# A change to a kernel

A Trainium2 kernel in raw Bass. Each change is traced through the code before it is run; then its result is given, and at the end why.

## The inputs

From the reference program:

~~~python
kernel_name = 'mk_seq_postln_d1_jaxref_r8_0b10b1'
~~~

The reference program's inputs, by name, type and shape:

~~~text
L0_attn_x: float32 [4, 1024, 128]
L0_attn_W_qkv: float32 [128, 3072]
L0_attn_W_f: float32 [64, 64]
L0_attn_b_f: float32 [64]
L0_attn_W_out: float32 [1024, 128]
L0_attn_b_out: float32 [128]
L0_ffn_W_exp: float32 [128, 512]
L0_ffn_b_exp: float32 [512]
L0_ffn_up_weights: float32 [9, 256, 2, 2]
L0_ffn_up_bias: float32 [512]
L0_ffn_down_weights: float32 [9, 256, 2, 2]
L0_ffn_W_con: float32 [512, 128]
L0_ffn_b_con: float32 [128]
L0_ffn_down_bias: float32 [128]
~~~

## The kernel

This version passes the check below. Parts that the changes do not touch are left out, as marked.

~~~python
import concourse.bass as bass
from concourse import mybir
from contextlib import ExitStack
def postln_linear_attention_butterfly_ffn_kernel(
    nc: bass.Bass,
    x: bass.AP,
    W_qkv: bass.AP,
    W_f: bass.AP,
    b_f: bass.AP,
    W_out: bass.AP,
    b_out: bass.AP,
    W_exp: bass.AP,
# ... lines 13 to 20 left out
):
# ... lines 22 to 25 left out
    BATCH, N, C = x.shape
    D = W_f.shape[0]
    HD = W_out.shape[0]
    HID = W_exp.shape[1]
    STAGES = up_weights.shape[0]
    PAIRS = HD // 128
    TILES = N // 128
    CH = 512
    CHUNKS = N // CH
    STEPS = CHUNKS * PAIRS
    QUADS = CH // 128
    QT = CH // 4
    HT = HID // 128
# ... lines 39 to 42 left out
    FIRST = TILES // 2
# ... lines 44 to 47 left out
    KRING = 3
    NRING = 4
    RC = 2
    XBUF = 4
    X1BUF = 4
    SLOTS = 43
    LAST = BATCH * CHUNKS - 1
    HALF = CH // 2
    def k_tiles(s):
        if s < FIRST:
            return [2 * s, 2 * s + 1]
        return [s + FIRST] if s + FIRST < ALLT else []
# ... lines 60 to 73 left out
    KX_SLOT = {TILES * b + FIRST + 1: b for b in range(BATCH)}
# ... lines 75 to 92 left out
    for n in range(ALLCH - 4):
        at = ATTN_LAST[n] + 3
        for i in range(HT):
            UPS[at + i] = [HT * n + i]
        DOWN_SLOT[at + HT] = n
        Y_SLOT[at + HT + 1] = n
    for n, ups, down, back in [(4, [33, 34, 35, 35], 36, 37), (5, [37, 37, 38, 38], 39, 42),
                               (6, [42, 42, 42, 42], None, None)]:
        for i in range(HT):
            UPS.setdefault(ups[i], []).append(HT * n + i)
        if n < LAST - 1:
# ... lines 104 to 116 stand in the diff
    ring_of = {}
    for s in range(SLOTS):
        order = []
        order += [("k", kt, 0) for kt in k_tiles(s)[:1]]
        if s in NORM_SLOT:
            order.append(("norm", NORM_SLOT[s]))
        order += [("q", i) for i in q_steps(s)[:1]]
        order += [("k", kt, 1) for kt in k_tiles(s)[:1]]
        order += [("k", kt, half) for kt in k_tiles(s)[1:] for half in range(2)]
        order += [("q", i) for i in q_steps(s)[1:]]
        if s in LATE_NORM_SLOT:
            order.append(("norm", LATE_NORM_SLOT[s]))
        order += [("up", f) for f in UPS.get(s, [])]
        for use in order:
# ... lines 131 to 140 stand in the diff
    ring_use = {n: use for use, n in ring_of.items()}
# ... lines 142 to 147 stand in the diff
            order.append(("ksum", KSUM_SLOT[s]))
        if s in ATT_T_SLOT:
            order.append(("attn", ATT_T_SLOT[s]))
        if s in MAPS_SLOT:
            order.append(("maps", *MAPS_SLOT[s]))
        if s == BIAS_T_SLOT:
# ... lines 154 to 159 stand in the diff
            order.append(("x1", X1T_SLOT[s]))
        for use in order:
            desk_of[use] = len(desk_of)
    for use in [("x1", LAST, 0), ("y", LAST, 0)]:
        desk_of[use] = len(desk_of)
# ... lines 165 to 175 left out
    with ctx:
# ... lines 177 to 180 left out
        def sem(name):
            return ctx.enter_context(nc.semaphore(name))
        wq_h = sb("wq_h", [128, HD], fp32r)
        wq_l = sb("wq_l", [128, HD], fp32r)
        wk_h = sb("wk_h", [128, HD], fp32r)
        wk_l = sb("wk_l", [128, HD], fp32r)
        vo = sb("vo", [128, 2 * PAIRS, 128])
# ... lines 188 to 195 left out
        bf_row = sb("bf_row", [128, D])
        bf_h = sb("bf_h", [128, D], fp32r)
        bf_rows = sb("bf_rows", [128, CH], fp32r)
        ones_r = sb("ones_r", [128, 128], fp32r)
        bf_minus = sb("bf_minus", [128, D])
        bf_times = sb("bf_times", [128, 1])
        x_part = sb("x_part", [128, BATCH, CHUNKS])
# ... lines 203 to 214 left out
        k_total = sb("k_total", [128, HD])
# ... lines 216 to 242 left out
        bias_rows = sb("bias_rows", [HT, 128])
        rows = sb("rows", [128, LOCAL * 256])
        coef_rows = rows[0:HT, :].rearrange("p (s n) -> p s n", s=LOCAL)
# ... lines 246 to 251 left out
        wcon_raw = qn[:, 0, :].rearrange("p (a c) -> p a c", a=HT)
        x1_flat = x1[:, :, :, :].rearrange("p r t c -> p (r t c)")
        coef_dn = [x1_flat[:, 2 * i * HID:2 * (i + 1) * HID] for i in range(2)]
        hid_flat = hid[:, :, :].rearrange("p r c -> p (r c)")
        coef_up = [hid_flat[:, 2 * i * HID:2 * (i + 1) * HID] for i in range(2)]
# ... lines 257 to 263 stand in the diff
        attn_ps = pb("attn_ps")
        kx_both = ctx.enter_context(nc.psum_tensor("kx_ps", [128, 2 * CH], fp32))
        kx_ps = [kx_both[:, 0:CH], kx_both[:, CH:2 * CH]]
        desk = pb("desk")
# ... lines 268 to 273 left out
        s_bfc = sem("bf_col_loaded")
        s_bias = sem("biases_loaded")
        s_xs = [sem(f"xs_{b}_loaded") for b in range(BATCH)]
        s_xs0 = sem("first_half_of_xs_0_loaded")
        s_wffn = sem("ffn_weights_loaded")
        s_yb = sem("up_bias_loaded")
        s_ccol = sem("bias_coefs_loaded")
        s_br = sem("bias_rows_butterfly")
# ... lines 282 to 287 left out
        s_bfz = sem("bf_rows_zeroed")
        s_bfh = sem("bf_hi")
        s_bfl = sem("bf_lo")
        s_wT = sem("wT_transposed")
        s_wTa = sem("wT_copied_act")
        s_wTd = sem("wT_copied_dve")
# ... lines 294 to 301 stand in the diff
        s_made = sem("ring_bank_made")
        s_taken = sem("ring_bank_taken")
        s_ktaken = sem("ring_bank_of_bare_k_taken")
        s_bfm = sem("bf_minus_done")
        s_xpart = sem("x_half_summed")
        s_xsum = sem("x_summed")
        s_dmade = sem("desk_made")
        s_dtaken = sem("desk_taken")
# ... lines 310 to 319 left out
        s_ks = sem("k_summed")
        s_kxt = sem("kx_half_added")
# ... lines 322 to 339 left out
        s_up = sem("up_butterfly")
        s_ub = sem("up_bias_butterfly")
        s_dn = sem("down_butterfly")
# ... lines 343 to 355 left out
        def k_summed(eng, b, t):
            eng.wait_ge(s_ks, b * (TILES - 1) + max(t, 1))
# ... lines 358 to 371 left out
        def _(sp):
            def column(dst, src):
                sp.dma_start(dst, src.rearrange("(p o) -> p o", o=1)).then_inc(s_bias, 16)
            def weights(part, done):
                cols = slice(part * HD, (part + 1) * HD)
                sp.dma_start(wqkv_raw[:, cols], W_qkv[:, cols]).then_inc(done, 16)
            def load_x(b, chunks, done):
                dst = xs[b][:, :, :].rearrange("p (h t) c -> p h t c", h=CHUNKS)
                sp.dma_start(dst[:, chunks, :, :], xs_view[b, :, chunks, :, :]).then_inc(done, 16)
            load_x(0, slice(0, 1), s_xs0)
            for half in range(2):
                cols = slice(HD + half * CH, HD + (half + 1) * CH)
# ... lines 384 to 400 left out
            def load_down(n):
                if n >= 2:
                    sp.wait_ge(s_dn, 3 * n - 4)
                row = down_weights[STAGES - 1 - n, :, :, :].rearrange("(o k) i j -> o (k i j)", o=1)
                sp.dma_start(coef_dn[n % 2], row.to_broadcast([128, 2 * HID])).then_inc(s_cd[n % 2], 16)
# ... lines 406 to 414 left out
            for st in range(LOCAL, STAGES):
                sp.dma_start(coef_cols[:, st - LOCAL, :, :],
                             up_weights[st, :, :, :].rearrange("(m p) i j -> p m (i j)", p=128)).then_inc(s_ccol, 16)
# ... lines 418 to 420 left out
            def spread(n):
                sp.wait_ge(s_r, n + 1)
                for j in range(4):
                    sp.dma_start(recip_rows[n, :, j * QT:(j + 1) * QT], recip[32 * j:32 * j + 2 * PAIRS, :])\
                        .then_inc(s_rst, 16)
                sp.wait_ge(s_rst, 64 * (n + 1))
                rows = recip_rows[n, :, :].rearrange("(o p h) t -> h o p t", o=1, h=2)
                for i in range(PAIRS // RC):
                    if n:
                        sp.wait_ge(s_qn, PAIRS * (n - 1) + RC * (i + 1))
                    for h in range(2):
                        sp.dma_start(recips[h * D:(h + 1) * D, i, :, :],
                                     rows[h, :, i * RC:(i + 1) * RC, :].to_broadcast([D, RC, CH]))\
                            .then_inc(s_rc[i], 16)
            def store_out(n):
                sp.wait_ge(s_yo, n + 1)
# ... lines 437 to 456 stand in the diff
                    store_out(n - 4)
                if n < ALLCH:
                    spread(n)
                if n == 1:
                    sp.wait_ge(s_br, 3 * LOCAL)
                    for dst, src in [(bout_row, b_out), (bdn_row, down_bias), (bcon_row, b_con)]:
                        sp.dma_start(dst, src.rearrange("(o n) -> o n", o=1).to_broadcast([128, C])).then_inc(s_rows, 16)
# ... lines 464 to 470 left out
        def _(pool):
# ... lines 472 to 490 left out
            def up_step(n):
                lo = 1 << n
# ... lines 493 to 495 left out
                if n:
                    pool.wait_ge(s_up, 3 * n)
                for f in range(2):
                    g.tensor_tensor(term_up[f].rearrange("p (hi j lo) -> p hi j lo", j=2, lo=lo), w[:, :, :, :, f],
                                    yv[:, :, f:f + 1, :].to_broadcast([128, HID // 2 // lo, 2, lo]),
                                    ALU.mult).then_inc(s_up, 1)
                pool.wait_ge(s_up, 3 * n + 2)
                g.tensor_tensor(y_up[:, :], term_up[0], term_up[1], ALU.add).then_inc(s_up, 1)
            def with_bias(n, tiles, done):
# ... lines 505 to 508 left out
                bias = bdn_row.rearrange("p (o c) -> p o c", o=1).to_broadcast([128, tiles.stop - tiles.start, C])
                g.tensor_tensor(y[:, n % 2, tiles, :], x1[:, n % X1BUF, tiles, :], bias, ALU.add).then_inc(s_pre, 1)
            def rstd_of(i, n):
                pool.wait_ge(s_ve[i], n + 1)
                g.tensor_tensor(rstd[i][:, :], var_eps[i][:, :], minus_half[:, :].to_broadcast([128, QUADS]),
                                ALU.pow).then_inc(s_rs[i], 1)
                if n in BY_ACT[i]:
                    pool.wait_ge(s_rs[i], n + 1)
# ... lines 517 to 525 stand in the diff
                    g.tensor_tensor(wup_l[:, :], y_up[:, :], wup_h[:, :].bitcast(fp32), ALU.subtract).then_inc(s_wul, 1)
                if s == WEIGHTS_SLOT:
                    pool.wait_ge(s_rows, 48)
                    g.tensor_tensor(bdn_row, bdn_row, bcon_row, ALU.add).then_inc(s_brow, 1)
# ... lines 530 to 535 left out
                if s == NO_KEYS + 2:
                    pool.wait_ge(s_kxt, 2 * TILES * BATCH)
                    last = xs[(BATCH - 1) % XBUF][:, (CHUNKS - 1) * QUADS:CHUNKS * QUADS, :]
                    g.tensor_tensor(last, last, bout_row.rearrange("p (o c) -> p o c", o=1)
                                    .to_broadcast([128, QUADS, C]), ALU.add).then_inc(s_xb, 1)
# ... lines 541 to 554 left out
        def _(pe):
            t_ = nc.tensor
            def product(dst, pairs, start, stop):
                for n, (lhsT, rhs) in enumerate(pairs):
                    last = t_.matmul(dst, lhsT, rhs, start=start and n == 0, stop=stop and n == len(pairs) - 1)
# ... lines 560 to 563 left out
            def transpose_tiles(dst, src):
                for i in range(QUADS):
                    last = t_.transpose(dst[:, i * 128:(i + 1) * 128], src(i), ident[:, :])
                return last
            def take_desk(use):
                if desk_of[use]:
                    pe.wait_ge(s_dtaken, desk_of[use])
# ... lines 571 to 573 left out
            def take_half(use):
                if use not in spare_of:
                    pe.wait_ge(s_dtaken, desk_of[use])
                elif spare_of[use]:
                    pe.wait_ge(s_staken, spare_of[use])
                else:
                    pe.wait_ge(s_dn, 3 * STAGES)
# ... lines 581 to 583 left out
            def fold_wf(grp, dst):
                for i in range(4):
                    col = (grp * 4 + i) * 128
                    last = t_.matmul(dst[:, i * 128:(i + 1) * 128], wT[:, col:col + 128], wf_diag[:, :],
                                     start=True, stop=True)
                last.then_inc(s_fold, 1)
            def fold_vo(n, dst):
                for i in range(2):
                    pair = 2 * n + i
# ... lines 593 to 599 stand in the diff
                    pe.wait_ge(s_xTh, CHUNKS * b + t // QUADS + 1)
                    if b:
                        pe.wait_ge(*half_taken(("x", b, t // QUADS)))
                    else:
                        pe.wait_ge(s_xTl, t // QUADS + 1)
                take_ring(("k", kt, half))
# ... lines 606 to 617 stand in the diff
                b, c, p = i // STEPS, i % STEPS // PAIRS, i % PAIRS
                take_ring(("q", i))
                cols = slice(c * CH, (c + 1) * CH)
                split(bank(("q", i))[:, :], (wq_h[:, p * 128:(p + 1) * 128], wq_l[:, p * 128:(p + 1) * 128]),
                      (xT_h[:, b % 2, cols], xT_l[:, b % 2, cols])).then_inc(s_made, 1)
            def add_kx(kt):
                b, t = kt // TILES, kt % TILES
                if t == 0:
                    pe.wait_ge(s_xs[b], 16)
                    if b:
# ... lines 628 to 633 stand in the diff
                              start=t == 0, stop=t == TILES - 1).then_inc(s_kxt, 1)
            def ksum(b):
                take_desk(("ksum", b))
                if b == 0:
                    pe.wait_ge(s_const, 3)
                k_summed(pe, b, TILES - 1)
                for p in range(PAIRS):
                    last = t_.matmul(desk[:, p:p + 1], k_total[:, p * 128:(p + 1) * 128], ones[:, :],
                                     start=True, stop=True)
                last.then_inc(s_dmade, 1)
            def norm(n):
                take_ring(("norm", n))
                pe.wait_ge(s_dtaken, desk_of["ksum", n // CHUNKS] + 1)
                emptied(pe, ("q", PAIRS * n + PAIRS - 1))
                dst = bank(("norm", n))
                for p in range(PAIRS):
                    for j in range(4):
                        last = t_.matmul(dst[32 * j:32 * j + 32, 0:QT], ksum_cols[:, p, :],
                                         q[:, (PAIRS * n + p) % QRING, j * QT:(j + 1) * QT],
                                         start=p == 0, stop=p == PAIRS - 1)
                last.then_inc(s_made, 1)
# ... lines 655 to 663 stand in the diff
                        last = t_.matmul(desk[h * D:(h + 1) * D, n * 128:(n + 1) * 128],
                                         kx[:, (2 * p + h) * D:(2 * p + h + 1) * D], vo[:, 2 * p + h, :],
                                         start=True, stop=True)
                last.then_inc(s_dmade, 1)
            def add_attn(a):
                b, c, p = a // STEPS, a % STEPS // PAIRS, a % PAIRS
                if c == 0 and p % (PAIRS // 2) == 0:
                    pe.wait_ge(s_dtaken, desk_of["maps", b, p // (PAIRS // 2)] + 1)
                if a == 0:
                    pe.wait_ge(s_dn, 3 * PS_LAST)
                elif p == 0:
                    pe.wait_ge(s_atc, a // PAIRS)
                if a >= BATCH * STEPS - PAIRS:
                    pe.wait_ge(s_qn, a + 1)
                    for i in range(QUADS):
                        tok = slice(i * 128, (i + 1) * 128)
                        last = t_.matmul(attn_ps[:, tok], qn[:, a % NRING, tok], m_whole[:, p, :],
                                         start=p == 0 and i == 0, stop=p == PAIRS - 1 and i == QUADS - 1)
                    last.then_inc(s_at, 1)
# ... lines 683 to 706 left out
            def up_tile(f):
# ... lines 708 to 714 left out
                cols = slice(i * 128, (i + 1) * 128)
                split(bank(("up", f))[:, :], (wup_h[:, cols], wup_l[:, cols]),
                      (x1T_h[:, :], x1T_l[:, :])).then_inc(s_made, 1)
            def down_group(n, i, dst):
                for j in range(HT):
# ... lines 720 to 722 left out
                    last = t_.matmul(dst, hid[:, j, i * 128:(i + 1) * 128], wdn[:, j, :],
# ... lines 724 to 729 left out
            def down(n):
                take_down(n)
                for i in range(QUADS):
                    last = down_group(n, i, spare_ps[:, i * 128:(i + 1) * 128])
# ... lines 734 to 754 left out
            for s in range(SLOTS):
# ... lines 756 to 799 left out
                if s in V_SLOT:
                    take_desk(("v", V_SLOT[s]))
                    transpose_weights(4 + V_SLOT[s], desk).then_inc(s_dmade, 1)
                for kt in kx_tiles(s)[1:]:
                    add_kx(kt)
                if s == WCON_SLOT:
                    take_desk(("wcon",))
                    pe.wait_ge(s_wffn, 32)
                    transpose_tiles(desk, lambda i: wcon_raw[:, i, :]).then_inc(s_dmade, 1)
# ... lines 809 to 815 left out
                for f in UPS.get(s, []):
                    up_tile(f)
                if s == BIAS_T_SLOT:
# ... lines 819 to 833 stand in the diff
                    transpose_x1(X1T_SLOT[s])
            def transpose_x1_half(g):
                use = ("x1", LAST, g)
                if g == 0:
                    take_desk(use)
                pe.wait_ge(s_x1, LAST + 1 + g)
                for i in range(2):
                    last = t_.transpose(half_bank(use)[:, i * 128:(i + 1) * 128], x1[:, LAST % X1BUF, 2 * g + i, :],
                                        ident[:, :])
                last.then_inc(half_made(use)[0], 1)
            def up_half(g):
                for i in range(HT):
# ... lines 846 to 849 left out
                    cols = slice(i * 128, (i + 1) * 128)
# ... lines 851 to 853 left out
            def down_before_last(i):
                down_group(LAST - 1, i, spare_ps[:, i * 128:(i + 1) * 128]).then_inc(s_dgrp, 1)
# ... lines 856 to 864 left out
            for g in range(2):
                use = ("y", LAST, g)
                pe.wait_ge(*half_taken(("x1", LAST, g)))
                for i in range(2):
                    last = down_group(LAST, 2 * g + i, half_bank(use)[:, i * 128:(i + 1) * 128])
                last.then_inc(half_made(use)[0], 1)
        @block.scalar
        def _(act):
            a_ = nc.scalar
# ... lines 874 to 878 left out
            def hi(dst, src, done):
                a_.activation(dst, src, ACT.Copy).then_inc(done, 1)
            def k_relu(kt, half):
                act.wait_ge(s_made, ring_of["k", kt, half] + 1)
                if half == 0 and kt >= KRING:
                    act.wait_ge(s_kxt, 2 * (kt - KRING) + 2)
                    k_summed(act, (kt - KRING) // TILES, (kt - KRING) % TILES)
                a_.activation(k[kt % KRING][:, half * CH:(half + 1) * CH], bank(("k", kt, half))[:, :],
                              ACT.Relu).then_inc(s_taken, 1)
# ... lines 888 to 900 left out
            def kx_copy(b):
                act.wait_ge(s_kxt, 2 * TILES * (b + 1))
                if b:
                    act.wait_ge(s_dmade, desk_of["maps", b - 1, 1] + 1)
                a_.activation(kx[:, :], kx_both[:, :], ACT.Copy).then_inc(s_kxc, 1)
            def m_hi(b, half):
                act.wait_ge(s_dmade, desk_of["maps", b, half] + 1)
# ... lines 908 to 910 left out
                if STEPS * b >= WHOLE:
                    a_.activation(m_whole[:, pairs, :].rearrange("p a c -> p (a c)"), desk[:, :], ACT.Copy)\
                        .then_inc(s_dtaken, 1)
                    return
                hi(m_h[:, pairs, :].rearrange("p a c -> p (a c)"), desk[:, :], s_mh)
            def xT_hi(b, c):
# ... lines 917 to 919 left out
                hi(xT_h[:, b % 2, c * CH:(c + 1) * CH], half_bank(("x", b, c))[:, :], s_xTh)
            def norm_eps(n):
                act.wait_ge(s_made, ring_of["norm", n] + 1)
                if n:
                    act.wait_ge(s_rst, 64 * n)
# ... lines 925 to 930 stand in the diff
            def x1T_hi(n):
                act.wait_ge(s_dmade, desk_of["x1", n] + 1)
                if n:
                    act.wait_ge(s_made, ring_of["up", HT * n - 1] + 1)
                hi(x1T_h[:, :], desk[:, :], s_x1h)
            def layer_norm_apply(i, n, dst, done):
                act.wait_ge(s_of[i], BY_ACT[i].index(n) + 1)
                for t in range(QUADS):
                    ins = a_.activation(dst[:, t, :], dst[:, t, :], ACT.Identity, bias=offset[i][:, t:t + 1],
                                        scale=rstd[i][:, t:t + 1])
                ins.then_inc(done, 1)
            def gelu(f):
# ... lines 943 to 946 left out
                a_.activation(hid[:, i, :], bank(("up", f))[:, :], ACT.Gelu, bias=bup_col[:, i:i + 1])\
                    .then_inc(s_taken, 1)
            act.wait_ge(s_xp, 1)
            hi(xT_h[:, 0, 0:CH], kx_ps[0], s_xTh)
            act.wait_ge(s_wT, 1)
            a_.activation(wT[:, 2 * CH:3 * CH], ring[0][:, :], ACT.Copy).then_inc(s_wTa, 1)
# ... lines 953 to 971 stand in the diff
                if s >= NO_KEYS:
                    for i in q_steps(s):
# ... lines 974 to 977 left out
                    qn_hi(a)
                if s < NO_KEYS:
# ... lines 980 to 986 stand in the diff
                if s <= APPLY_END and s - 1 in ATT_T_SLOT:
                    layer_norm_apply(0, ATT_T_SLOT[s - 1], x1[:, ATT_T_SLOT[s - 1] % X1BUF, :, :], s_x1)
                if s <= APPLY_END and s - 1 in Y_SLOT:
                    layer_norm_apply(1, Y_SLOT[s - 1], y[:, Y_SLOT[s - 1] % 2, :, :], s_yo)
# ... lines 991 to 1007 stand in the diff
                                  ACT.Copy).then_inc(s_dtaken, 1)
                if s < NO_KEYS:
# ... lines 1010 to 1013 left out
                for f in UPS.get(s, []):
                    if f == 0:
                        act.wait_ge(s_bc, 1)
# ... lines 1017 to 1032 stand in the diff
                if s in X1T_SLOT:
                    x1T_hi(X1T_SLOT[s])
            halves = [slice(g * HALF, (g + 1) * HALF) for g in range(2)]
            act.wait_ge(s_made, ring_of["up", HT * LAST - 1] + 1)
            for g, tok in enumerate(halves):
                act.wait_ge(*half_made(("x1", LAST, g)))
                hi(x1T_h[:, tok], half_bank(("x1", LAST, g))[:, 0:HALF], s_x1h)
# ... lines 1040 to 1048 left out
        def _(dve):
            v = nc.vector
            def lo(dst, src, high, done):
                v.tensor_tensor(dst, src, high.bitcast(fp32), ALU.subtract).then_inc(done, 1)
            def down_step(n):
                lo = 1 << (STAGES - 1 - n)
                w = coef_dn[n % 2].rearrange("p (hi lo j f) -> p hi j f lo", lo=lo, j=2, f=2)
                yv = (spare_ps if n > PS_STEP else y_dn_first)[:, :].rearrange("p (hi j lo) -> p hi j lo", j=2, lo=lo)
# ... lines 1057 to 1063 stand in the diff
                else:
                    dve.wait_ge(s_dtaken, desk_of["wcon",] + 1)
                for j in range(2):
                    v.tensor_tensor(terms[j].rearrange("p (hi f lo) -> p hi f lo", f=2, lo=lo), w[:, :, j, :, :],
                                    yv[:, :, j:j + 1, :].to_broadcast([128, HID // 2 // lo, 2, lo]),
# ... lines 1069 to 1090 stand in the diff
                dve.wait_ge(s_dtaken, desk_of["bias",] + 1)
                for n in range(STAGES - LOCAL):
                    if n:
                        dve.wait_ge(s_ub, 3)
                    for f in range(2):
# ... lines 1096 to 1103 left out
                        v.tensor_tensor(out, w, yf.to_broadcast([128, 2, 2]), ALU.mult).then_inc(s_ub, 1)
                    dve.wait_ge(s_ub, 3 * n + 2)
                    v.memset(scratch[:, :], 0.0)
                    v.tensor_tensor(y_bias[:, :], term_bias[:, 0, :], term_bias[:, 1, :], ALU.add).then_inc(s_ub, 1)
# ... lines 1108 to 1127 stand in the diff
                                       ALU.mult, ALU.add).then_inc(s_kxc, 1)
# ... lines 1129 to 1134 stand in the diff
                    v.tensor_tensor(k_total[:, :], k[(kt - 1) % KRING][:, :], k[kt % KRING][:, :],
                                    ALU.add).then_inc(s_ks, 1)
                else:
                    k_summed(dve, b, t - 1)
                    v.tensor_tensor(k_total[:, :], k_total[:, :], k[kt % KRING][:, :], ALU.add).then_inc(s_ks, 1)
            def ksum_mask(b):
# ... lines 1141 to 1147 stand in the diff
                                           ALU.add, ALU.mult).then_inc(s_dtaken, 1)
                    return
                v.tensor_tensor(ksum_cols[:, :, :], head_mask[:, :, :],
                                desk[:, 0:PAIRS].rearrange("p (a o) -> p a o", o=1).to_broadcast([128, PAIRS, 32]),
                                ALU.mult).then_inc(s_dtaken, 1)
# ... lines 1153 to 1186 left out
            def layer_norm_end(i, n, dst, done):
                dve.wait_ge(s_rs[i], n + 1)
                for t in range(QUADS):
                    ins = v.tensor_scalar(dst[:, t, :], dst[:, t, :], mean_var[i][:, t, 0:1], rstd[i][:, t:t + 1],
                                          ALU.subtract, ALU.mult)
                ins.then_inc(done, 1)
            def add_x(n):
                b, c = n // CHUNKS, n % CHUNKS
                dve.wait_ge(s_dmade, desk_of["attn", n] + 1)
                if n >= X1BUF:
                    dve.wait_ge(s_pre, n - X1BUF + 1)
                v.tensor_tensor(x1[:, n % X1BUF, :, :], desk[:, :].rearrange("p (t c) -> p t c", t=QUADS),
                                xs[b % XBUF][:, c * QUADS:(c + 1) * QUADS, :], ALU.add).then_inc(s_dtaken, 1)
                dve.wait_ge(s_dtaken, desk_of["attn", n] + 1)
                layer_norm(0, n, x1[:, n % X1BUF, :, :])
            def residual(n):
# ... lines 1203 to 1207 left out
                v.tensor_tensor(y[:, n % 2, :, :], spare_ps[:, :].rearrange("p (t c) -> p t c", t=QUADS),
                                y[:, n % 2, :, :], ALU.add).then_inc(s_staken, 1)
                dve.wait_ge(*half_taken(("down", n)))
                layer_norm(1, n, y[:, n % 2, :, :])
# ... lines 1212 to 1218 stand in the diff
            def x1T_lo(n):
                dve.wait_ge(s_x1h, n + 1)
                lo(x1T_l[:, :], desk[:, :], x1T_h[:, :], s_dtaken)
            v.memset(wout_diag, 0.0).then_inc(s_zero, 1)
            dve.wait_ge(s_xTh, 1)
# ... lines 1224 to 1257 stand in the diff
                    normalise_q(a)
                if s in NORM_SLOT:
# ... lines 1260 to 1262 left out
                if s - 1 in XT_SLOT:
                    xT_lo(*XT_SLOT[s - 1])
# ... lines 1265 to 1276 stand in the diff
                if s in ATT_T_SLOT:
                    add_x(ATT_T_SLOT[s])
# ... lines 1279 to 1283 left out
                    normalise_q(spreads(s)[1])
                if s in ATT_T_SLOT and s >= APPLY_END:
# ... lines 1286 to 1304 stand in the diff
                if s == BIAS_T_SLOT:
                    bias_end()
                if s == WEIGHTS_SLOT:
                    dve.wait_ge(s_bias, 16 * (1 + HT))
                    dve.wait_ge(s_ub, 3 * (STAGES - LOCAL))
                    v.tensor_tensor(bup_col[:, :], bup_raw[:, :], y_bias[:, :], ALU.add).then_inc(s_bc, 1)
            def layer_norm_half(i, g, src, other, dst, done):
                v.tensor_tensor(dst, src.rearrange("p (t c) -> p t c", t=2), other, ALU.add).then_inc(done[0], 1)
# ... lines 1313 to 1320 left out
                v.tensor_scalar(var_eps[i][:, 2 * g:2 * g + 2], mean_var[i][:, 2 * g:2 * g + 2, 1], LN_EPS, 1.0, ALU.add,
                                ALU.mult).then_inc(s_ve[i], 1)
            def layer_norm_half_end(i, g, dst, done):
                dve.wait_ge(s_rs[i], done_by(i) + 1 + g)
                for t in range(2 * g, 2 * g + 2):
                    ins = v.tensor_scalar(dst[:, t, :], dst[:, t, :], mean_var[i][:, t, 0:1], rstd[i][:, t:t + 1],
# ... lines 1327 to 1358 left out
def kernel(**inputs):
# ... lines 1360 to 1365 left out
    for name in _INS:
        a = _np.ascontiguousarray(inputs[name])
        arrays[f"in_{name}_dram"] = a
        args.append(nc.dram_tensor(f"in_{name}_dram", a.shape, _mybir.dt.from_np(a.dtype), kind="ExternalInput").ap())
    shape = inputs['L0_attn_x'].shape
    args.append(nc.dram_tensor("out_0_dram", shape, _mybir.dt.from_np(_np.dtype('float32')), kind="ExternalOutput").ap())
# ... lines 1372 to 1374 left out
~~~

## The check

Each version is built for the chip and then run in the instruction-level simulator with its race detector on. The run must end, and the outputs must be finite and agree with the reference within bounds. A version can fail by a data race, a semaphore race, a deadlock, NaN or inf, wrong values, a read of memory that it has not written, or a refusal by the build. The simulator fills memory that was never written with NaN and refuses most reads of bytes that still belong to an earlier tile.

## Change 1, to the kernel above

~~~diff
--- before.py
+++ after.py
@@ -104,13 +104,12 @@
             DOWN_SLOT[down] = n
             Y_SLOT[back] = n
     WEIGHTS_SLOT = 16
-    WDN_SLOT = 13
+    WDN_SLOT = 14
     APPLY_END = 35
-    DOWN_STEP_SLOT = {1: 0, 2: 1, 3: 2, 5: 3, 6: 4, 7: 5, 8: 6, 9: 7, 12: 8}
-    PS_STEP = 3
-    PS_LAST = 7
-    BIAS_SLOT = {10: [0, 1], 11: [2, 3], 12: [4, 5], 13: [6]}
-    BIAS_T_SLOT = 14
+    DOWN_STEP_SLOT = {5: 0, 6: 1, 7: 2, 8: 3, 9: 4, 10: 5, 11: 6, 12: 7, 13: 8}
+    PS_STEP = 0
+    PS_LAST = 6
+    BIAS_T_SLOT = 12
     LOCAL = 7
     BY_ACT = [[n for s, n in ATT_T_SLOT.items() if s < APPLY_END],
               [n for s, n in Y_SLOT.items() if s < APPLY_END] + [LAST - 1]]
@@ -131,10 +130,13 @@
             ring_of[use] = len(ring_of)
     for use in [("up", HT * LAST + i, g) for g in range(2) for i in range(HT)]:
         ring_of[use] = len(ring_of)
-    BARE = 2 * TILES
+    BARE = [0, 2, 3]
+    PLAIN = 1
+    def bare(kt):
+        return kt // TILES in BARE
     k_taken, taken = {}, {}
     for use in ring_of:
-        if use[0] == "k" and use[1] >= BARE:
+        if use[0] == "k" and bare(use[1]):
             k_taken[use] = len(k_taken) + 1
         else:
             taken[use] = len(taken) + 1
@@ -142,6 +144,7 @@
     desk_of = {("wq",): 0, ("wcon",): 1, ("v", 0): 2, ("v", 1): 3}
     WCON_SLOT = 0
     V_SLOT = {1: 0, 2: 1}
+    VO_SLOT = {3: 0, 4: 1, 5: 2, 7: 3}
     for s in range(SLOTS):
         order = []
         if s in KSUM_SLOT:
@@ -154,6 +157,8 @@
             order.append(("bias",))
         if s in XT_SLOT and s <= max(DOWN_STEP_SLOT):
             order.append(("x", *XT_SLOT[s]))
+        if s in VO_SLOT:
+            order.append(("vo", VO_SLOT[s]))
         if s == WDN_SLOT:
             order.append(("wdn",))
         if s in X1T_SLOT:
@@ -257,7 +262,7 @@
         y_flat = y[:, :, :, :].rearrange("p r t c -> p (r t c)")
         y_dn_first = recips[:, 0, 0, :]
         y_dn = x1_flat[:, 3 * CH:4 * CH]
-        bias_row_term = x1_flat[0:HT, 2 * CH:2 * CH + 256].rearrange("p (f n) -> p f n", f=2)
+        bias_row_term = y_flat[0:HT, 0:256].rearrange("p (f n) -> p f n", f=2)
         term_up = [y_flat[:, i * HID:(i + 1) * HID] for i in range(2)]
         ring = [pb(f"ring{i}") for i in range(3)]
         spare_ps = pb("spare_ps")
@@ -294,8 +299,6 @@
         s_fold = sem("folded")
         s_wh = sem("folded_hi")
         s_wl = sem("folded_lo")
-        s_voa = sem("vo_copied_act")
-        s_vod = sem("vo_copied_dve")
         s_xp = sem("first_x_transposed")
         s_xTh = sem("xT_hi")
         s_xTl = sem("first_xT_lo")
@@ -437,20 +440,20 @@
                 sp.dma_start(out_view[n, :, :, :], y[:, n % 2, :, :]).then_inc(s_out[n % 2], 16)
             load_up(2)
             load_up(3)
-            load_down(2)
             load_up(4)
-            load_down(3)
+            for b in range(2, BATCH):
+                load_x(b, slice(0, CHUNKS), s_xs[b])
             load_up(5)
             load_up(6)
-            load_down(4)
             load_up(7)
             load_up(8)
-            for b in range(2, BATCH):
-                load_x(b, slice(0, CHUNKS), s_xs[b])
+            load_down(2)
+            load_down(3)
+            load_down(4)
             load_down(5)
+            spread(0)
             load_down(6)
             load_down(7)
-            spread(0)
             load_down(8)
             for n in range(1, LAST + 4):
                 if n >= 4:
@@ -517,9 +520,28 @@
                     pool.wait_ge(s_mm[i], BY_ACT[i].index(n) + 1)
                     g.tensor_tensor(offset[i][:, :], mean_minus[i][:, :], rstd[i][:, :],
                                     ALU.mult).then_inc(s_of[i], 1)
+            def bias_row_step(st):
+                lo_ = 1 << st
+                w = coef_rows[:, st, :].rearrange("p (hi lo j f) -> p hi j lo f", lo=lo_, j=2, f=2)
+                yb = bias_rows[:, :].rearrange("p (hi f lo) -> p hi f lo", f=2, lo=lo_)
+                if st:
+                    pool.wait_ge(s_br, 3 * st)
+                else:
+                    pool.wait_ge(s_yb, 16)
+                    pool.wait_ge(s_ccol, 16 * (1 + STAGES - LOCAL))
+                for f in range(2):
+                    g.tensor_tensor(bias_row_term[:, f, :].rearrange("p (hi j lo) -> p hi j lo", j=2, lo=lo_),
+                                    w[:, :, :, :, f], yb[:, :, f:f + 1, :].to_broadcast([HT, 64 // lo_, 2, lo_]),
+                                    ALU.mult).then_inc(s_br, 1)
+                pool.wait_ge(s_br, 3 * st + 2)
+                g.tensor_tensor(bias_rows[:, :], bias_row_term[:, 0, :], bias_row_term[:, 1, :],
+                                ALU.add).then_inc(s_br, 1)
             pool.wait_ge(s_wffn, 32)
             for n in range(STAGES):
                 up_step(n)
+            pool.wait_ge(s_up, 3 * STAGES)
+            for st in range(LOCAL):
+                bias_row_step(st)
             for s in range(SLOTS):
                 if s == WEIGHTS_SLOT:
                     pool.wait_ge(s_wuh, 1)
@@ -593,7 +615,7 @@
                     col = 2 * HD + pair * 128
                     last = t_.matmul(dst[:, i * 256:(i + 1) * 256], wT[:, col:col + 128],
                                      wout_diag[:, pair, :, :].rearrange("p h c -> p (h c)"), start=True, stop=True)
-                last.then_inc(s_fold, 1)
+                last.then_inc(s_dmade, 1)
             def project_k(kt, half):
                 b, t = kt // TILES, kt % TILES
                 if half == 0 and t % QUADS == 0:
@@ -606,12 +628,12 @@
                 tok = slice(t * 128, (t + 1) * 128)
                 cols = slice(half * CH, (half + 1) * CH)
                 dst = bank(("k", kt, half))[:, :]
-                if kt >= BARE:
+                if bare(kt):
                     split(dst, (xT_h[:, b % 2, tok], xT_l[:, b % 2, tok]), (wk_h[:, cols], wk_l[:, cols]))\
                         .then_inc(s_made, 1)
                     return
                 split(dst, (xT_h[:, b % 2, tok], xT_l[:, b % 2, tok]), (wk_h[:, cols], wk_l[:, cols]), stop=False)
-                if kt == 0 and half == 0:
+                if kt == TILES * PLAIN and half == 0:
                     pe.wait_ge(s_bfl, 1)
                 t_.matmul(dst, ones_r[:, :], bf_rows[:, :], start=False, stop=True).then_inc(s_made, 1)
             def project_q(i):
@@ -628,6 +650,7 @@
                         pe.wait_ge(s_kxc, b)
                     else:
                         pe.wait_ge(s_xTl, 2)
+                        pe.wait_ge(s_xpart, 2)
                 emptied(pe, ("k", kt, 1))
                 for half in range(2):
                     t_.matmul(kx_ps[half], xs[b % XBUF][:, t, :], k[kt % KRING][:, half * CH:(half + 1) * CH],
@@ -655,9 +678,6 @@
             def head_maps(b, half):
                 take_desk(("maps", b, half))
                 pe.wait_ge(s_kxc, b + 1)
-                if b == 0:
-                    pe.wait_ge(s_voa, 2)
-                    pe.wait_ge(s_vod, 2)
                 for n in range(PAIRS // 2):
                     p = half * (PAIRS // 2) + n
                     for h in range(2):
@@ -819,15 +839,10 @@
                     bias_columns()
                 if s in XT_SLOT:
                     transpose_x(*XT_SLOT[s])
-                if s == 3:
+                if s in VO_SLOT:
+                    take_desk(("vo", VO_SLOT[s]))
                     pe.wait_ge(s_wout, 32)
-                    fold_vo(0, attn_ps)
-                    fold_vo(1, spare_ps)
-                if s == 4:
-                    pe.wait_ge(s_voa, 1)
-                    fold_vo(2, attn_ps)
-                    pe.wait_ge(s_vod, 1)
-                    fold_vo(3, spare_ps)
+                    fold_vo(VO_SLOT[s], desk)
                 if s == WDN_SLOT:
                     ffn_weights()
                 if s in X1T_SLOT:
@@ -925,6 +940,9 @@
                 a_.activation(recip[:, :], bank(("norm", n))[:, 0:QT], ACT.Copy, bias=NORM_EPS).then_inc(s_taken, 1)
             def attn_copy(n):
                 act.wait_ge(s_at, PAIRS * (n + 1))
+                if n == 0:
+                    act.wait_ge(s_dn, 3 * STAGES)
+                    act.wait_ge(s_bias, 16 * (1 + HT))
                 if n:
                     act.wait_ge(s_dmade, desk_of["attn", n - 1] + 1)
                 a_.activation(attnT[:, :], attn_ps[:, :], ACT.Identity, bias=bout_col[:, :]).then_inc(s_atc, 1)
@@ -953,19 +971,16 @@
             act.wait_ge(s_fold, 1)
             hi(wk_h[:, 0:CH], attn_ps[:, :], s_wh)
             act.wait_ge(s_bf, 16)
-            act.wait_ge(s_bfz, 1)
-            hi(bf_h[:, :], bf_row[:, :], s_bfh)
-            hi(bf_rows[0:1, :].rearrange("p (h d) -> p h d", d=D),
-               bf_row[0:1, :].rearrange("p (o d) -> p o d", o=1).to_broadcast([1, CH // D, D]), s_bfh)
+            a_.activation(bf_minus[:, :], bf_row[:, :], ACT.Copy, scale=-1.0).then_inc(s_bfm, 1)
             act.wait_ge(s_fold, 2)
             hi(wk_h[:, CH:2 * CH], spare_ps[:, :], s_wh)
             act.wait_ge(s_xp, 2)
             hi(xT_h[:, 0, CH:2 * CH], kx_ps[1], s_xTh)
             for s in range(SLOTS):
-                if s in KX_SLOT and TILES * KX_SLOT[s] < BARE:
+                if KX_SLOT.get(s) == PLAIN:
                     kx_copy(KX_SLOT[s])
                 for kt in k_tiles(s)[:1]:
-                    if kt < BARE:
+                    if not bare(kt):
                         k_relu(kt, 0)
                 if s in NORM_SLOT:
                     norm_eps(NORM_SLOT[s])
@@ -980,7 +995,7 @@
                     for i in q_steps(s)[:1]:
                         q_relu(i)
                 for kt in k_tiles(s)[:1]:
-                    if kt < BARE:
+                    if not bare(kt):
                         k_relu(kt, 1)
                 for a in split_spreads(s)[1:]:
                     qn_hi(a)
@@ -991,17 +1006,15 @@
                 if s == 0:
                     act.wait_ge(s_wT, 3)
                     a_.activation(wT[:, CH:2 * CH], attn_ps[:, :], ACT.Copy).then_inc(s_wTa, 1)
-                    k_relu(1, 0)
                     for half, fold in enumerate([spare_ps, attn_ps]):
                         act.wait_ge(s_fold, half + 3)
                         hi(wq_h[:, half * CH:(half + 1) * CH], fold[:, :], s_wh)
                 for n in range(LAST):
                     if ATTN_LAST[n] == s:
                         attn_copy(n)
-                for kt in k_tiles(s)[1:]:
-                    if s:
-                        k_relu(kt, 0)
-                    k_relu(kt, 1)
+                if s == WCON_SLOT:
+                    act.wait_ge(s_dmade, desk_of["wcon",] + 1)
+                    a_.activation(y_dn_first, desk[:, :], ACT.Copy).then_inc(s_dtaken, 1)
                 if s in V_SLOT:
                     act.wait_ge(s_dmade, desk_of["v", V_SLOT[s]] + 1)
                     a_.activation(wT[:, (4 + V_SLOT[s]) * CH:(5 + V_SLOT[s]) * CH], desk[:, :],
@@ -1017,16 +1030,17 @@
                     gelu(f)
                 if s in XT_SLOT:
                     xT_hi(*XT_SLOT[s])
-                if s == 3:
-                    act.wait_ge(s_fold, 5)
-                    a_.activation(vo[:, 0:4, :].rearrange("p a m -> p (a m)"), attn_ps[:, :], ACT.Copy).then_inc(s_voa, 1)
-                if s == 4:
-                    act.wait_ge(s_fold, 7)
-                    a_.activation(vo[:, 8:12, :].rearrange("p a m -> p (a m)"), attn_ps[:, :], ACT.Copy).then_inc(s_voa, 1)
-                if s == 5:
-                    act.wait_ge(s_bias, 16 * (1 + HT))
-                    a_.activation(bf_minus[:, :], bf_row[:, :], ACT.Copy, scale=-1.0).then_inc(s_bfm, 1)
+                if s in VO_SLOT:
+                    act.wait_ge(s_dmade, desk_of["vo", VO_SLOT[s]] + 1)
+                    a_.activation(vo[:, 4 * VO_SLOT[s]:4 * VO_SLOT[s] + 4, :].rearrange("p a m -> p (a m)"), desk[:, :],
+                                  ACT.Copy).then_inc(s_dtaken, 1)
+                if s == 2:
+                    act.wait_ge(s_bfc, 32)
                     a_.activation(bf_times[:, :], bf_col[:, :], ACT.Copy, scale=float(N)).then_inc(s_bfm, 1)
+                    act.wait_ge(s_bfz, 1)
+                    hi(bf_h[:, :], bf_row[:, :], s_bfh)
+                    hi(bf_rows[0:1, :].rearrange("p (h d) -> p h d", d=D),
+                       bf_row[0:1, :].rearrange("p (o d) -> p o d", o=1).to_broadcast([1, CH // D, D]), s_bfh)
                 if s == WEIGHTS_SLOT:
                     act.wait_ge(s_up, 3 * STAGES)
                     hi(wup_h[:, :], y_up[:, :], s_wuh)
@@ -1057,7 +1071,7 @@
                 terms = [late[:, 0, :], attn_ps[:, :] if PS_STEP <= n < PS_LAST else late[:, 1, :]]
                 made = y_dn_first if n < PS_STEP else spare_ps if n < STAGES - 1 else y_dn
                 if n == PS_STEP:
-                    dve.wait_ge(s_voa, 2)
+                    dve.wait_ge(s_ks, TILES - 1)
                 dve.wait_ge(s_cd[n % 2], 16 * (n // 2 + 1))
                 if n:
                     dve.wait_ge(s_dn, 3 * n)
@@ -1069,22 +1083,6 @@
                                     ALU.mult).then_inc(s_dn, 1)
                 dve.wait_ge(s_dn, 3 * n + 2)
                 v.tensor_tensor(made[:, :], terms[0], terms[1], ALU.add).then_inc(s_dn, 1)
-            def bias_row_step(st):
-                lo_ = 1 << st
-                w = coef_rows[:, st, :].rearrange("p (hi lo j f) -> p hi j lo f", lo=lo_, j=2, f=2)
-                yb = bias_rows[:, :].rearrange("p (hi f lo) -> p hi f lo", f=2, lo=lo_)
-                if st:
-                    dve.wait_ge(s_br, 3 * st)
-                else:
-                    dve.wait_ge(s_yb, 16)
-                    dve.wait_ge(s_ccol, 16 * (1 + STAGES - LOCAL))
-                for f in range(2):
-                    v.tensor_tensor(bias_row_term[:, f, :].rearrange("p (hi j lo) -> p hi j lo", j=2, lo=lo_),
-                                    w[:, :, :, :, f], yb[:, :, f:f + 1, :].to_broadcast([HT, 64 // lo_, 2, lo_]),
-                                    ALU.mult).then_inc(s_br, 1)
-                dve.wait_ge(s_br, 3 * st + 2)
-                v.tensor_tensor(bias_rows[:, :], bias_row_term[:, 0, :], bias_row_term[:, 1, :],
-                                ALU.add).then_inc(s_br, 1)
             def bias_end():
                 dve.wait_ge(s_dmade, desk_of["bias",] + 1)
                 v.tensor_copy(y_bias[:, :], desk[:, 0:HT]).then_inc(s_dtaken, 1)
@@ -1108,20 +1106,22 @@
             def k_max(kt, half):
                 dve.wait_ge(s_made, ring_of["k", kt, half] + 1)
                 if half == 0:
-                    if kt == BARE:
-                        dve.wait_ge(s_bfm, 2)
-                    dve.wait_ge(s_kxt, 2 * (kt - KRING) + 2)
-                    k_summed(dve, (kt - KRING) // TILES, (kt - KRING) % TILES)
+                    if kt == 0:
+                        dve.wait_ge(s_bfm, 1)
+                    if kt >= KRING:
+                        dve.wait_ge(s_kxt, 2 * (kt - KRING) + 2)
+                        k_summed(dve, (kt - KRING) // TILES, (kt - KRING) % TILES)
                 v.tensor_tensor(k[kt % KRING][:, half * CH:(half + 1) * CH].rearrange("p (h d) -> p h d", d=D),
                                 bank(("k", kt, half))[:, :].rearrange("p (h d) -> p h d", d=D),
                                 bf_minus[:, :].rearrange("p (o d) -> p o d", o=1).to_broadcast([128, CH // D, D]),
                                 ALU.max).then_inc(s_ktaken, 1)
             def kx_end(b):
-                dve.wait_ge(s_xpart, CHUNKS * (b - BARE // TILES + 1))
+                dve.wait_ge(s_xpart, CHUNKS * (BARE.index(b) + 1))
                 v.tensor_tensor(x_sum[:, b:b + 1], x_part[:, b, 0:1], x_part[:, b, 1:2], ALU.add).then_inc(s_xsum, 1)
                 dve.wait_ge(s_kxt, 2 * TILES * (b + 1))
-                dve.wait_ge(s_dmade, desk_of["maps", b - 1, 1] + 1)
-                dve.wait_ge(s_xsum, b - BARE // TILES + 1)
+                if b:
+                    dve.wait_ge(s_dmade, desk_of["maps", b - 1, 1] + 1)
+                dve.wait_ge(s_xsum, BARE.index(b) + 1)
                 v.scalar_tensor_tensor(kx[:, :].rearrange("p (h d) -> p h d", d=D),
                                        bf_row[:, :].rearrange("p (o d) -> p o d", o=1).to_broadcast([128, HD // D, D]),
                                        x_sum[:, b:b + 1], kx_both[:, :].rearrange("p (h d) -> p h d", d=D),
@@ -1129,6 +1129,16 @@
             def k_sum(kt):
                 b, t = kt // TILES, kt % TILES
                 emptied(dve, ("k", kt, 1))
+                if b == 0:
+                    if t > 1:
+                        k_summed(dve, b, t - 1)
+                    for half, part in enumerate([attn_ps, spare_ps]):
+                        cols = slice(half * CH, (half + 1) * CH)
+                        ins = v.tensor_tensor(k_total[:, cols] if t == TILES - 1 else part[:, :],
+                                              k[(kt - 1) % KRING][:, cols] if t == 1 else part[:, :],
+                                              k[kt % KRING][:, cols], ALU.add)
+                    ins.then_inc(s_ks, 1)
+                    return
                 if t == 1:
                     if b:
                         dve.wait_ge(s_dmade, desk_of["ksum", b - 1] + 1)
@@ -1141,7 +1151,9 @@
                 dve.wait_ge(s_dmade, desk_of["ksum", b] + 1)
                 if b:
                     dve.wait_ge(s_made, ring_of["norm", CHUNKS * b - 1] + 1)
-                if TILES * b >= BARE:
+                if b in BARE:
+                    if b == BARE[0]:
+                        dve.wait_ge(s_bfm, 2)
                     v.scalar_tensor_tensor(ksum_cols[:, :, :],
                                            desk[:, 0:PAIRS].rearrange("p (a o) -> p a o", o=1)
                                            .to_broadcast([128, PAIRS, 32]), bf_times[:, :], head_mask[:, :, :],
@@ -1212,7 +1224,7 @@
             def xT_lo(b, c):
                 dve.wait_ge(s_xTh, CHUNKS * b + c + 1)
                 src = half_bank(("x", b, c))[:, :]
-                if TILES * b >= BARE:
+                if b in BARE:
                     v.reduce_sum(x_part[:, b, c:c + 1], src, axis=mybir.AxisListType.X).then_inc(s_xpart, 1)
                 lo(xT_l[:, b % 2, c * CH:(c + 1) * CH], src, xT_h[:, b % 2, c * CH:(c + 1) * CH],
                    half_taken(("x", b, c))[0])
@@ -1224,34 +1236,46 @@
             lo(xT_l[:, 0, 0:CH], kx_ps[0], xT_h[:, 0, 0:CH], s_xTl)
             dve.wait_ge(s_wT, 2)
             v.tensor_copy(wT[:, 3 * CH:4 * CH], ring[1][:, :]).then_inc(s_wTd, 1)
-            dve.wait_ge(s_wh, 1)
-            lo(wk_l[:, 0:CH], attn_ps[:, :], wk_h[:, 0:CH], s_wl)
-            dve.wait_ge(s_bfh, 2)
-            low_row = bf_rows[32:33, :].rearrange("p (h d) -> p h d", d=D)
-            b_row, b_high = (r[32:33, :].rearrange("p (o d) -> p o d", o=1).to_broadcast([1, CH // D, D])
-                             for r in (bf_row, bf_h.bitcast(fp32)))
-            v.tensor_tensor(low_row, b_row, b_high, ALU.subtract).then_inc(s_bfl, 1)
-            dve.wait_ge(s_wh, 2)
-            lo(wk_l[:, CH:2 * CH], spare_ps[:, :], wk_h[:, CH:2 * CH], s_wl)
+            v.reduce_sum(x_part[:, 0, 0:1], kx_ps[0], axis=mybir.AxisListType.X).then_inc(s_xpart, 1)
+            for half, fold in enumerate([attn_ps, spare_ps]):
+                cols = slice(half * CH, (half + 1) * CH)
+                dve.wait_ge(s_wh, half + 1)
+                lo(wk_l[:, cols], fold[:, :], wk_h[:, cols], s_wl)
+            k_max(0, 0)
             dve.wait_ge(s_xTh, 2)
             lo(xT_l[:, 0, CH:2 * CH], kx_ps[1], xT_h[:, 0, CH:2 * CH], s_xTl)
+            k_max(0, 1)
             dve.wait_ge(s_dmade, desk_of["wq",] + 1)
             v.tensor_copy(wT[:, 0:CH], desk[:, :]).then_inc(s_dtaken, 1)
+            k_max(1, 0)
+            v.reduce_sum(x_part[:, 0, 1:2], kx_ps[1], axis=mybir.AxisListType.X).then_inc(s_xpart, 1)
             for s in range(SLOTS):
                 if s in KSUM_SLOT:
                     if s == min(KSUM_SLOT):
                         dve.wait_ge(s_const, 7)
                     ksum_mask(KSUM_SLOT[s])
-                if s in KX_SLOT and TILES * KX_SLOT[s] >= BARE:
+                if KX_SLOT.get(s) in BARE:
                     kx_end(KX_SLOT[s])
                 for kt in k_tiles(s)[:1]:
-                    if kt >= BARE:
+                    if bare(kt) and s >= FIRST:
                         k_max(kt, 0)
                 if s == 0:
                     for half, fold in enumerate([spare_ps, attn_ps]):
                         cols = slice(half * CH, (half + 1) * CH)
                         dve.wait_ge(s_wh, 3 + half)
                         lo(wq_l[:, cols], fold[:, :], wq_h[:, cols], s_wl)
+                    k_max(1, 1)
+                elif s < FIRST:
+                    for i in range(2):
+                        k_max(2 * s + i, 0)
+                        k_max(2 * s + i, 1)
+                        k_sum(2 * s - 1 + i)
+                if s == 3:
+                    dve.wait_ge(s_bfh, 2)
+                    low_row = bf_rows[32:33, :].rearrange("p (h d) -> p h d", d=D)
+                    b_row, b_high = (r[32:33, :].rearrange("p (o d) -> p o d", o=1).to_broadcast([1, CH // D, D])
+                                     for r in (bf_row, bf_h.bitcast(fp32)))
+                    v.tensor_tensor(low_row, b_row, b_high, ALU.subtract).then_inc(s_bfl, 1)
                 for a in spreads(s)[:1]:
                     normalise_q(a)
                 for a in split_spreads(s)[1:]:
@@ -1265,12 +1289,12 @@
                 if s - 1 in X1T_SLOT:
                     x1T_lo(X1T_SLOT[s - 1])
                 for kt in kx_tiles(s):
-                    if kt % TILES:
+                    if kt % TILES and s >= FIRST:
                         k_sum(kt)
                 for a in split_spreads(s)[:1]:
                     qn_lo(a)
                 for kt in k_tiles(s)[:1]:
-                    if kt >= BARE:
+                    if bare(kt) and s >= FIRST:
                         k_max(kt, 1)
                 if s in LATE_NORM_SLOT:
                     reciprocal(LATE_NORM_SLOT[s])
@@ -1286,19 +1310,8 @@
                     layer_norm_end(0, ATT_T_SLOT[s], x1[:, ATT_T_SLOT[s] % X1BUF, :, :], s_x1)
                 if s in Y_SLOT and s >= APPLY_END and Y_SLOT[s] < LAST - 2:
                     layer_norm_end(1, Y_SLOT[s], y[:, Y_SLOT[s] % 2, :, :], s_yo)
-                if s == WCON_SLOT:
-                    dve.wait_ge(s_dmade, desk_of["wcon",] + 1)
-                    v.tensor_copy(y_dn_first, desk[:, :]).then_inc(s_dtaken, 1)
-                if s == 3:
-                    dve.wait_ge(s_fold, 6)
-                    v.tensor_copy(vo[:, 4:8, :].rearrange("p a m -> p (a m)"), spare_ps[:, :]).then_inc(s_vod, 1)
-                if s == 4:
-                    dve.wait_ge(s_fold, 8)
-                    v.tensor_copy(vo[:, 12:16, :].rearrange("p a m -> p (a m)"), spare_ps[:, :]).then_inc(s_vod, 1)
                 if s in DOWN_STEP_SLOT:
                     down_step(DOWN_STEP_SLOT[s])
-                for st in BIAS_SLOT.get(s, []):
-                    bias_row_step(st)
                 if s == WDN_SLOT:
                     dve.wait_ge(s_dmade, desk_of["wdn",] + 1)
                     v.tensor_copy(wdn[:, :, :].rearrange("p a c -> p (a c)"), desk[:, :]).then_inc(s_dtaken, 1)
~~~

### Trace

1. Hunks in order.
   - Slot tables: `WDN_SLOT` 13→14. Down steps move to slots 5..13. `PS_STEP`=0, `PS_LAST`=6, `BIAS_T_SLOT`=12.
   - `BARE` becomes the batch list [0, 2, 3]; `k_taken`/`taken` are renumbered.
   - `VO_SLOT` adds four desk uses.
   - `bias_row_term` moves from x1 to y.
   - `s_voa`/`s_vod` go.
   - SP: `load_x(2..3)` moves earlier, `load_down` later, and `spread(0)` sits after `load_down(5)`.
   - Pool: `bias_row_step` arrives from DVE.
   - PE: `fold_vo` targets desk, the `s_bfl` wait moves to kt 8, and `add_kx(0)` gains `s_xpart` 2.
   - ACT: `attn_copy(0)` gains two waits, `bf_minus` comes early, `bf_times`/`bf_h`/`bf_rows` move to slot 2, and ACT copies wcon and vo.
   - DVE: `k_max` covers batch 0, `k_sum` accumulates in attn_ps/spare_ps, and `kx_end`/`ksum_mask` cover batch 0. The down step 0 wait becomes `s_ks`.

2. Sizes: C=128, CH=512, D=64, HD=1024, HID=512, HT=4, STAGES=9 (steps 0..8). Slot formulas with `KX_SLOT` 8b+5 fit TILES=8, FIRST=4, CHUNKS=2, BATCH=4.

3. k ring for batch 0. DVE runs k_max(0,0), (0,1), (1,0), then (1,1) in slot 0. Slot 1 gives k_max(2), k_sum(1), k_max(3), k_sum(2). Does k_max(3) overwrite k[0] too soon? It waits `s_kxt` ≥ 2 and `k_summed(0,0)`, which is max(0,1)=1, met by k_sum(1) just before. Slot 2: k_max(4) waits kxt 4 and s_ks 1; k_max(5) waits kxt 6 and s_ks 2. Slot 3: k_max(7) waits kxt 10 and s_ks 4. All of these are issued earlier. Slot 4 takes k_sum(7) through `kx_tiles(s)`. Its body is left out; [2s-1, 2s] in early slots fits `KX_SLOT` 5 and the new loop.

4. Does the batch 0 sum race inside PSUM? At t=1 it writes both banks from k[0], k[1]. At t>1 it waits `s_ks` t-1, and the increment sits on the second half. The Trainium skill's PSUM page allows VectorE one PSUM tensor input and fp32 writes; each add has one. At t=7 it writes k_total. The banks' prior readers are ACT's `wq_h` copies, closed by `s_wh` 3 and 4 before k_sum(1), and DVE's own `wq_l` subtractions, closed by k_sum(1)'s wait for the take of k_max(1,1), which DVE issues after them. Seven increments match `b * (TILES - 1)`.

5. Down steps. Step 0 in slot 5 waits `s_ks` 7, so both accumulators are free. With `PS_STEP`=0, `yv` is y_dn_first at n=0 and spare_ps afterwards; steps 0..7 write spare_ps and step 8 writes y_dn. The term in attn_ps lasts through step 5, and `add_attn(0)` waits 3*6=18, step 5's final add. y_dn lies in coef_dn[1], whose last reader is step 7, closed by `dve.wait_ge(s_dn, 3 * n)`.

6. SP order. `load_down(2)` needs s_dn 2 (slot 5), `load_down(5)` needs 11 (step 3, slot 8). Then `spread(0)` writes recips, which holds y_dn_first. Is step 0's read over? `load_down(2)` waited s_dn 2 earlier on SP, so yes. Could SP be stuck? `spread(0)` has no s_qn wait at n=0. It needs s_r 1, then load_down(6..8) need steps 4..6 (slots 9..11). A cycle would arise with normalise_q(0) or norm 1 on DVE before step 3 in slot 8, or with the reciprocal of norm 0 behind step 6. Those tables are left out. The up slots fit ATTN_LAST[0]=14 (n=3 ends just before 33), so attention starts near slot 11 and its spread near 10, after slot 8.

7. Start-up cycle check. DVE: wk_l twice, k_max(0,0) needs PE's first product, which needs wk_l and `s_xTl` 1, both earlier. Then xT_lo, k_max(0,1), the wq copy, k_max(1,0), wq_l, k_max(1,1). The old ACT order had (0,*), wT, k_relu(1,0), wq_h, then (1,1), so PE makes k(1,0) before the wq folds; the new DVE order agrees. `add_kx(0)` waits s_xpart 2, whose second reduce follows k_max(1,0). The PE position of `add_kx(0)` is left out; nothing printed puts it ahead of k(1,0).

8. Is bf_minus ready? ACT makes it after `s_bf` 16; k_max(0,0) waits `s_bfm` 1. bf_times waits `s_bfc` 32. The loads are left out, but two D=64 halves fill 128 partitions, giving 32. `ksum_mask(0)` waits s_bfm 2. bf_rows: Pool zero → `s_bfz` → ACT `s_bfh` 2 → DVE slot 3 `s_bfl` → PE at kt 8 in slot 4, and kt 8 is the first tile not bare.

9. kx. `kx_end(0)` waits xpart 2, kxt 16, xsum 1; batches 2 and 3 wait xpart 4 and 6, xsum 2 and 3. The two start-up reduces add batch 0's two and xT_lo adds two for each of batches 2 and 3, so the counts match. Batch 1's ACT copy waits maps(0,1), which waited s_kxc 1, so increments from two engines are ordered. Overwriting kx_ps after the reduces is closed by the s_xpart wait in `add_kx(0)`; both reduces follow the matching s_xTh waits, so ACT is not on the bank then.

10. vo through desk. Copies write vo[4n:4n+4], pairs 2n and 2n+1. Are they there before head_maps? The removed waits are replaced by `take_desk`, which waits all earlier desk uses. vo 0, 1 (slots 3, 4) serve half 0; vo 2, 3 (5, 7) serve half 1. Within a slot maps precede vo, so half 1 must lie after slot 7; `MAPS_SLOT` is left out, though M is needed only near slots 11 to 13. The x desk use is freed by xT_lo one slot later. ACT issues xT_hi before its vo wait, and DVE reaches xT_lo without vo.

11. Bias rows on Pool. bias_row_term overlaps term_up; `pool.wait_ge(s_up, 3 * STAGES)` closes it. Partitions 0..3 belong to one Q7 core and every step waits on s_br. All operands are SBUF, as GpSimd requires. s_br reaches 21, matching the SP wait 3*LOCAL. y is next written in with_bias.

12. wcon: ACT copies desk to recips, step 0 waits `desk_of["wcon",] + 1`. PE took desk after DVE's wq increment, so s_dtaken stays ordered. attn_copy(0) waits s_dn 27 in about slot 14, after step 8 in slot 13. s_bias 80 is loaded by SP early, so bout_col is covered.

13. Forecast: every printed hazard closes. The riskiest new access is the k_sum accumulator in attn_ps/spare_ps against the down steps, closed by `dve.wait_ge(s_ks, TILES - 1)`. Remaining doubt lies in the left-out slot tables (maps against vo 3, norm 1 against `spread(0)`) and in what `late` overlaps.

Verdict before the run: it passes the check (chance of passing: 75 in 100).

### Result

The version passed the check. It also gave the right result on a Trainium2 chip.

## Why change 1 passed

A near version deadlocked:

~~~text
DeadlockException: Deadlock detected!
simulate(): machine quiescent with 16 timeline(s) still parked — deadlock:
  Core 0: DVE waits for PE, PE waits for ACT, ACT waits for DVE.
  Core 0: DVE is stuck at I-3364 (TensorCopy, kernel.py:1317): desk_made (Sem144) 
~~~

From that version to this one:

~~~diff
--- before.py
+++ after.py
@@ -110,5 +110,5 @@
     PS_STEP = 0
     PS_LAST = 6
-    BIAS_T_SLOT = 14
+    BIAS_T_SLOT = 12
     LOCAL = 7
     BY_ACT = [[n for s, n in ATT_T_SLOT.items() if s < APPLY_END],
~~~

The easiest place to break was the desk order. `desk_of` numbers `("bias",)` before `("wdn",)` within a slot, and PE issues `bias_columns()` before `ffn_weights()`. DVE does the reverse: its `if s == WDN_SLOT:` copy stands before `if s == BIAS_T_SLOT:` and `bias_end()`.

The change moves `WDN_SLOT` to 14. With `BIAS_T_SLOT = 14`, DVE waits for wdn on `s_dmade` before it reaches `bias_end()`, the only taker of the bias desk. `take_desk` waits on the count of all earlier takes, so PE cannot fill the desk with wdn. Counted from the last hunk header, the message's `kernel.py:1317` is `v.tensor_copy(wdn[...], desk[:, :])`, waiting on `desk_made`.

`BIAS_T_SLOT = 12` puts `bias_end()` two DVE slots before the wdn copy, so the bias take precedes the wdn wait. The kernel before the change used 13 for wdn and 14 for bias, again two different slots, with takes in desk order.

The message's cycle also passes through ACT. The wait that adds ACT is not named; the DVE and PE part alone already closes. The rule comes from the code: a single shared desk must be consumed in the order of `desk_of`. The stuck line in the message and the one-line difference agree with it.

The trace in hindsight. The forecast was right. One detail of step 4 is false: at t=1 both inputs of the add are k tiles, which PE reads as matmul operands and so are in SBUF, so that add has no PSUM input. At most one is what the rule asks, and its conclusion stands. No step compared DVE's order of the bias and wdn takes with `desk_of`, though step 1 lists both slot changes. Step 13's "every printed hazard closes" therefore claimed more than was tested. Steps 4, 5, 9 and 11 rest on printed lines, and their counts are right. Steps 3, 6, 7, 8, 10 and 12 rested in part on left-out lines or fitted values: `kx_tiles`, `ATTN_LAST`, `MAPS_SLOT`, the position of `add_kx(0)`, the loads behind `s_bfc`, and the load order of `s_bias`. The pass settles that the maps and vo 3, and `spread(0)` and the first norms, do not block each other, and that `late` caused no reported fault.

To carry over. When a slot constant moves in a kernel whose engines share one buffer through ordered counts, check, for every two uses that now fall in one slot, that the consumer's code takes them in the order in which the producer numbers them.
